# A change to a kernel

A Trainium2 kernel in raw Bass. Each change is traced through the code before it is run; then its result is given, and at the end why.

## The inputs

From the reference program:

~~~python
kernel_name = 'mk_rec_standalone_d1_rec_r8_4cb43b'
~~~

The reference program's inputs, by name, type and shape:

~~~text
r_inputs: float32 [2048, 51, 128]
L0_rec_gru_W: float32 [128, 384]
L0_rec_gru_U: float32 [128, 384]
L0_rec_gru_b: float32 [2, 384]
L0_rec_att_W1: float32 [512, 128]
L0_rec_att_b1: float32 [128]
L0_rec_att_W2: float32 [128, 64]
L0_rec_att_b2: float32 [64]
L0_rec_att_W3: float32 [64, 1]
L0_rec_att_b3: float32 [1]
L0_rec_au_Wu: float32 [128, 128]
L0_rec_au_bu: float32 [128]
L0_rec_au_Uu: float32 [128, 128]
L0_rec_au_Wr: float32 [128, 128]
L0_rec_au_br: float32 [128]
L0_rec_au_Ur: float32 [128, 128]
L0_rec_au_Wc: float32 [128, 128]
L0_rec_au_bc: float32 [128]
L0_rec_au_Uc: float32 [128, 128]
L0_rec_bn_gamma: float32 [256]
L0_rec_bn_beta: float32 [256]
L0_rec_bn_mean: float32 [256]
L0_rec_bn_var: float32 [256]
L0_rec_d_W1: float32 [256, 256]
L0_rec_d_b1: float32 [256]
L0_rec_d_W2: float32 [256, 128]
L0_rec_d_b2: float32 [128]
L0_rec_f_W: float32 [128, 1]
L0_rec_f_b: float32 [1]
~~~

## The kernel

This version passes the check below. Parts that the changes do not touch are left out, as marked.

~~~python
from contextlib import ExitStack
import concourse.bass as bass
from concourse import mybir
ALU = mybir.AluOpType
ACT = mybir.ActivationFunctionType
F32 = mybir.dt.float32
F16 = mybir.dt.float16
I32 = mybir.dt.int32
P = 128
H = P // 2
CH = 512
NC = 4
# ... lines 13 to 15 left out
NEWTON = 4
B_XH, B_A1, B_HH, B_R, B_A2, B_GHH, B_Z, B_GXH = range(8)
B_SCORE, B_GR, B_GU = B_R, B_R, B_Z
B_PAIR = (B_XH, B_A2)
B_R0, B_Z0, B_XH0 = (B_R, B_A2), (B_Z, B_GHH), (B_XH, B_HH)
# ... lines 21 to 27 stand in the diff
    at, out = 0, {}
    for name, n in widths:
        out[name] = slice(at, at + n)
        at += n
# ... lines 32 to 34 left out
PACK_ATT, N_ATT = columns([("W1b", P), ("W1c", P), ("W1a_W1d_W2", 2 * P + H), ("w3", 1),
                           ("b1", 1), ("b2", 1), ("b3", 1)])
PACK_REST, N_REST = columns([("gated", 6 * P), ("b_gated", 3), ("gamma", 2), ("beta", 2), ("mean", 2), ("var", 2),
                             ("D1", 4 * P), ("D2", 2 * P), ("F", 1), ("b_d1", 2), ("b_d2", 1), ("b_f", 1)])
def rec_kernel(nc, xs, pack_gru, pack_state, pack_att, pack_rest, out):
    T = xs.shape[0] - 1
    NB = xs.shape[2]
    assert NB == NC * CH and xs.shape[1] == P
    ITEMS = NC * T
    LAG = 10
    HIST = 3 * NC
    LOOP_LO = 4 * NC
    LOOP_HI = ITEMS - NC
    LAST = ITEMS + LAG + 1
# ... lines 49 to 61 left out
        return low in (FIRST_SCORED, LAST_SCORED) or (low % NC == SCORED % NC and NC <= low - SCORED < ITEMS - NC)
# ... lines 63 to 65 left out
        if isinstance(n, int) and n in (FIRST_SCORED, LAST_SCORED):
# ... lines 67 to 75 left out
    with ExitStack() as ctx:
        def sb(name, shape, dt=F32):
            return ctx.enter_context(nc.sbuf_tensor(name, shape, dt))
        def sem(name):
            return ctx.enter_context(nc.semaphore(name))
# ... lines 81 to 83 left out
        p_rest = sb("p_rest", [P, N_REST])
# ... lines 85 to 94 left out
        bn_t = sb("bn_t", [P, 6, 2])
        x32 = sb("x32", [P, NC, CH])
        x_hi = sb("x_hi", [P, NC, CH], F16)
        x_lo = sb("x_lo", [P, NC, CH], F16)
        h32 = sb("h32", [P, NC, CH])
        h_hi = sb("h_hi", [P, HIST, CH], F16)
        h_lo = sb("h_lo", [P, HIST, CH], F16)
        g32 = sb("g32", [P, NC, CH])
# ... lines 103 to 109 stand in the diff
        t = sb("t", [P, 2, CH])
        hc = sb("hc", [P, 2, CH])
        d = sb("d", [P, 2, CH])
        hn = sb("hn", [P, 2, CH])
        hn_hi = sb("hn_hi", [P, 2, CH], F16)
        hn_lo = sb("hn_lo", [P, 2, CH], F16)
        a1_hi = sb("a1_hi", [P, NC, CH], F16)
        a1_lo = sb("a1_lo", [P, NC, CH], F16)
        a2_hi = sb("a2_hi", [P, 2, CH], F16)
        a2_lo = sb("a2_lo", [P, 2, CH], F16)
        s_rows = sb("s_rows", [P, CH])
        score_rows = nc.dram_tensor("score_rows", (NC, CH), F32, kind="Internal").ap()
        gr = sb("gr", [P, 2, CH])
# ... lines 123 to 129 stand in the diff
        y1 = sb("y1", [P, 2, 2, CH])
        y2p = sb("y2p", [P, 2, CH])
        y2 = sb("y2", [P, 2, CH])
        y = c_news
        ps = ctx.enter_context(nc.psum_tensor("ps", [P, 8, CH], F32))
        gru_b = p_gru[:, PACK_GRU["b"]]
        b_h, b_hs = gru_b[:, 2:3], gru_b[:, 5:6]
        b_gated = p_rest[:, PACK_REST["b_gated"]]
        dw1 = p_rest[:, PACK_REST["D1"]]
        dw2 = p_rest[:, PACK_REST["D2"]].rearrange("p (k m) -> p k m", k=2)
        gru_landed, state_landed = sem("gru_landed"), sem("state_landed")
        att_landed, rest_landed = sem("att_landed"), sem("rest_landed")
        news_landed = [sem(f"news_landed{c}") for c in range(NC)]
        x_landed = [sem(f"x_landed{c}") for c in range(NC)]
        zeroed, warm = sem("zeroed"), sem("warm")
        prep = sem("prep")
        b_ready = sem("b_ready")
        gru_half, gru_split = sem("gru_half"), sem("gru_split")
        state_half, state_split = sem("state_half"), sem("state_split")
        att_half, att_split = sem("att_half"), sem("att_split")
        gated_half, gated_split = sem("gated_half"), sem("gated_split")
        bn_ready = sem("bn_ready")
        news_pe, c_ready = sem("news_pe"), sem("c_ready")
        xhi_ready, xlo_ready = sem("xhi_ready"), sem("xlo_ready")
        r_pe, hh_pe, z_pe, xh_pe = sem("r_pe"), sem("hh_pe"), sem("z_pe"), sem("xh_pe")
        r_ready, z_ready, hc_ready = sem("r_ready"), sem("z_ready"), sem("hc_ready")
        t1_ready, t2_ready = sem("t1_ready"), sem("t2_ready")
        d_ready, e_ready, h_ready = sem("d_ready"), sem("e_ready"), sem("h_ready")
        d_early = sem("d_early")
        hhi_ready, hlo_ready = sem("hhi_ready"), sem("hlo_ready")
        hn_ready, hnhi_ready, hnlo_ready = sem("hn_ready"), sem("hnhi_ready"), sem("hnlo_ready")
        a1_pe, a1p_ready, a1hi_ready, a1lo_ready = sem("a1_pe"), sem("a1p_ready"), sem("a1hi_ready"), sem("a1lo_ready")
        a2_pe, a2p_ready = [sem(f"a2_pe{p}") for p in range(2)], [sem(f"a2p_ready{p}") for p in range(2)]
        a2hi_ready, a2lo_ready = [sem(f"a2hi_ready{p}") for p in range(2)], [sem(f"a2lo_ready{p}") for p in range(2)]
        score_pe, s_ready = sem("score_pe"), sem("s_ready")
        rows_stored, score_landed = sem("rows_stored"), sem("score_landed")
        gr_pe, ghh_pe, gxh_pe, gu_pe = sem("gr_pe"), sem("ghh_pe"), sem("gxh_pe"), sem("gu_pe")
        gr_ready, gu_ready, gc_ready = sem("gr_ready"), sem("gu_ready"), sem("gc_ready")
# ... lines 168 to 176 stand in the diff
        block = ctx.enter_context(nc.Block())
        @block.sync
        def _(sp):
            def load_x(step, c):
                return sp.dma_start(x32[:, c, :], xs[step, :, c * CH:(c + 1) * CH])
            def load_news(c):
                sp.dma_start(news[:, c, :], xs[T, :, c * CH:(c + 1) * CH]).then_inc(news_landed[c], 16)
            sp.dma_start(p_gru[:, :], pack_gru).then_inc(gru_landed, 16)
# ... lines 185 to 187 left out
            sp.dma_start(p_state[:, :], pack_state).then_inc(state_landed, 16)
            sp.dma_start(p_att[:, :], pack_att).then_inc(att_landed, 16)
            load_news(0)
            load_news(1)
            def load_step(step, c):
                sp.wait_ge(xlo_ready, 4 * step + (c - 3))
                load_x(step, c).then_inc(x_landed[c], 16)
            def spread_scores(scored, used, stored):
                sp.wait_ge(s_ready, scored)
                if used is not None:
                    sp.wait_ge(gus_ready, used)
                sp.dma_start(score_rows[:, :], s_rows[0:P:P // NC, :]).then_inc(rows_stored, 16)
                sp.wait_ge(rows_stored, stored)
                sp.dma_start(score[:, :, :], score_rows.partition_broadcast(P)).then_inc(score_landed, 16)
# ... lines 202 to 207 left out
            sp.dma_start(p_rest[:, :], pack_rest).then_inc(rest_landed, 16)
# ... lines 209 to 213 left out
                    spread_scores(NC, None, 16)
            with sp.Fori(4, T) as step:
                for c in range(NC):
# ... lines 217 to 224 stand in the diff
        @block.gpsimd
        def _(pool):
            g = nc.gpsimd
            g.memset(hn_hi[:, 0, :], 0.0).then_inc(warm, 1)
            g.memset(ones[:, :], 1.0).then_inc(zeroed, 1)
            g.memset(g32[:, :, :], 0.0).then_inc(zeroed, 1)
            def state_news(item, count):
                c, k = item % NC, item % 2
                if isinstance(item, int) and item < NC:
                    pool.wait_ge(news_landed[c], 16)
                pool.wait_ge(h_ready, count)
                g.tensor_tensor(hn[:, k, :], h32[:, c, :], news[:, c, :], ALU.mult).then_inc(hn_ready, 1)
            def state_news_low(item, count):
                k = item % 2
                pool.wait_ge(hnhi_ready, count)
                g.tensor_tensor(hn_lo[:, k, :], hn[:, k, :], hn_hi[:, k, :], ALU.subtract).then_inc(hnlo_ready, 1)
            def state_low(item, count):
                c = item % NC
                pool.wait_ge(hhi_ready, count)
                g.tensor_tensor(h_lo[:, item % HIST, :], h32[:, c, :], h_hi[:, item % HIST, :], ALU.subtract).then_inc(hlo_ready, 1)
            def input_low(item, count):
                c = item % NC
                pool.wait_ge(xhi_ready, count)
                g.tensor_tensor(x_lo[:, c, :], x32[:, c, :], x_hi[:, c, :], ALU.subtract).then_inc(xlo_ready, 1)
            def split_state():
# ... lines 250 to 254 left out
                g.tensor_tensor(lo, p_state[:, :], hi, ALU.subtract).then_inc(state_split, 1)
            def early(low):
# ... lines 257 to 260 left out
                if has(low - LAG - 1):
                    gated_share(low - LAG - 1, low - LAG, 4 * NC)
                if has(low - 1):
# ... lines 264 to 273 stand in the diff
            split_state()
            def slot(s0, off):
                low = off + (s0 if isinstance(s0, int) else LOOP_LO)
                def at(lag):
                    return s0 + (off - lag + 1)
                def landed(lag):
                    return 4 * (s0 + (off - lag - (low - lag) % NC)) + 16
                if has(low - LAG - 4) and has(low - LAG - 4 + NC):
                    c = (low - LAG - 4) % NC
                    pool.wait_ge(ghi_ready, at(LAG + 4))
                    g.tensor_tensor(g_lo[:, c, :], g32[:, c, :], g_hi[:, c, :], ALU.subtract).then_inc(glo_ready, 1)
                if has(low - 1):
                    state_news(low - 1, at(1))
                if has(low - LAG - 1):
                    c, k = (low - LAG - 1) % NC, (low - LAG - 1) % 2
                    pool.wait_ge(gu_ready, at(LAG + 1))
                    pool.wait_ge(score_landed, landed(LAG + 1))
                    g.tensor_tensor(gus[:, k, :], gu[:, k, :], score[:, c, :], ALU.mult).then_inc(gus_ready, 1)
# ... lines 292 to 294 left out
                if has(low):
                    c, k = low % NC, low % 2
                    pool.wait_ge(hc_ready, at(0))
                    g.tensor_tensor(d[:, k, :], h32[:, c, :], hc[:, k, :], ALU.subtract).then_inc(d_ready, EARLY + 1 if low == EARLY else 1)
# ... lines 299 to 304 left out
            with pool.Fori(LOOP_LO, LOOP_HI, HIST) as s0:
                for off in range(HIST):
                    slot(s0, off)
            for s in range(LOOP_HI, ITEMS):
                slot(s - s % NC, s % NC)
            def gated_low(item):
                c = item % NC
                pool.wait_ge(ghi_ready, item + 1)
                g.tensor_tensor(g_lo[:, c, :], g32[:, c, :], g_hi[:, c, :], ALU.subtract).then_inc(glo_ready, 1)
            def late(low):
                item = low - LAG
                if low == ITEMS:
                    gated_low(item - 4)
                if low == ITEMS:
# ... lines 319 to 339 stand in the diff
        def _(act):
            a = nc.scalar
            a.dma_start(x32[:, 0, :], xs[0, :, 0:CH]).then_inc(x_landed[0], 16)
            act.wait_ge(zeroed, 1)
            a.activation(spare[:, :], ones[:, 0:1], ACT.Sigmoid)
            def reset_first(c):
                act.wait_ge(r_pe, c + 1)
                a.activation(r[:, c % 2, :], ps[:, B_R0[c % 2], :], ACT.Sigmoid, bias=b_zr[:, 1:2]).then_inc(r_ready, 1)
            def candidate_first(c):
                act.wait_ge(t2_ready, c + 1)
                a.activation(hc[:, c % 2, :], t[:, c % 2, :], ACT.Tanh, bias=b_h).then_inc(hc_ready, 1)
            def update_first(c):
                act.wait_ge(z_pe, c + 1)
                a.activation(ps[:, B_Z0[c % 2], :], ps[:, B_Z0[c % 2], :], ACT.Sigmoid, bias=b_keep[:, 0:1],
                             scale=-1.0).then_inc(z_ready, 1)
            def state_high(item, count):
                act.wait_ge(h_ready, count)
                a.activation(h_hi[:, item % HIST, :], h32[:, item % NC, :], ACT.Copy).then_inc(hhi_ready, 1)
            def state_news_high(item, count):
                act.wait_ge(hn_ready, count)
                a.activation(hn_hi[:, item % 2, :], hn[:, item % 2, :], ACT.Copy).then_inc(hnhi_ready, 1)
# ... lines 361 to 363 left out
            def news_part(c):
                act.wait_ge(news_pe, c + 1)
                a.activation(c_news[:, c, :], ps[:, B_NEWS[c], :], ACT.Identity,
                             bias=p_att[:, PACK_ATT["b1"]]).then_inc(c_ready, 1)
# ... lines 368 to 413 left out
            def relu_2(p, count):
                act.wait_ge(a2_pe[p], count)
                a.activation(ps[:, B_PAIR[p], :], ps[:, B_PAIR[p], :], ACT.Relu, bias=b_att2[:, 0:1],
                             scale=w3_col[:, 3:4]).then_inc(a2p_ready[p], NC)
# ... lines 418 to 420 left out
            def score_rows_of(count, stored, bank=B_SCORE):
# ... lines 422 to 424 left out
                a.activation(s_rows[:, :], ps[:, bank, :], ACT.Sigmoid,
                             bias=p_att[:, PACK_ATT["b3"]]).then_inc(s_ready, NC)
# ... lines 427 to 468 left out
            def slot(s0, off):
# ... lines 470 to 472 left out
                def late(lag):
                    return s0 + (off - lag + 1 - NC)
# ... lines 475 to 498 left out
                if has(low - LAG):
                    act.wait_ge(gu_pe, at(LAG))
                    a.activation(gu[:, (low - LAG) % 2, :], ps[:, B_GU, :], ACT.Sigmoid, bias=b_gated[:, 0:1]).then_inc(gu_ready, 1)
                if has(low + 3):
                    input_high(low + 3, 4 * (s0 + (off + 3 - (low + 3) % NC)) + 16, at(1))
                if has(low):
                    k = low % 2
                    act.wait_ge(t2_ready, at(0))
                    a.activation(hc[:, k, :], t[:, k, :], ACT.Tanh, bias=b_h).then_inc(hc_ready, 1)
                if has(low - LAG - 3) and has(low - LAG - 3 + NC):
                    c = (low - LAG - 3) % NC
                    act.wait_ge(g_ready, at(LAG + 3))
                    a.activation(g_hi[:, c, :], g32[:, c, :], ACT.Copy).then_inc(ghi_ready, 1)
                if has(low - LAG):
                    act.wait_ge(gr_pe, late(LAG))
                    a.activation(gr[:, (low - LAG) % 2, :], ps[:, B_GR, :], ACT.Sigmoid, bias=b_gated[:, 1:2]).then_inc(gr_ready, 1)
                if has(low):
                    act.wait_ge(z_pe, at(0))
                    a.activation(ps[:, B_Z, :], ps[:, B_Z, :], ACT.Sigmoid, bias=b_zr[:, 0:1]).then_inc(z_ready, 1)
            for s in range(NC, EARLY):
                early(s)
            for s in range(EARLY, LOOP_LO):
                slot(s - s % NC, s % NC)
# ... lines 522 to 532 stand in the diff
                    a.activation(y1p[:, c % 2, k, :], ps[:, B_D1[c][k], :], ACT.Identity,
                                 bias=b_d1[:, k:k + 1]).then_inc(y1p_ready, 1)
            def head_2(c):
                act.wait_ge(d2_pe, c + 1)
# ... lines 537 to 547 stand in the diff
                    score_rows_of(scored(low - 1), 4 * scored(low - 1) - 16, late_score_bank(low - 1))
                if pairs_of(low - 1):
                    relu_2(0, ITEMS)
                    high_2(0, ITEMS)
                act.wait_ge(gt2_ready, item - NC)
                a.activation(ps[:, gxh_bank(item - 1), :], gt[:, (item - 1) % 2, :], ACT.Tanh, bias=b_gated[:, 2:3]).then_inc(gc_ready, 1)
                if low == ITEMS:
                    state_high((ITEMS - 1) % HIST, ITEMS)
                if pairs_of(low - 1):
                    relu_2(1, ITEMS)
                    high_2(1, ITEMS)
                if has(low - 2):
                    relu_1_high(low - 2, low - 1)
                if low == ITEMS:
                    state_news_high(ITEMS - 1, ITEMS)
                if has(item):
# ... lines 564 to 594 stand in the diff
            head_2(1)
# ... lines 596 to 603 stand in the diff
            v = nc.vector
            def split(lo, src, half, ready):
                n = src.shape[1] // P
                hi_part = w_hi[:, lo:lo + n, :].rearrange("p k m -> p (k m)")
                lo_part = w_lo[:, lo:lo + n, :].rearrange("p k m -> p (k m)")
                v.tensor_copy(hi_part, src).then_inc(half, 1)
                dve.wait_ge(half, 1)
                v.tensor_tensor(lo_part, src, hi_part, ALU.subtract).then_inc(ready, 1)
            def split_gated_low(k):
# ... lines 613 to 615 left out
                v.tensor_tensor(lo, p_rest[:, PACK_REST["gated"]][:, 3 * k * P:(3 * k + 3) * P], hi, ALU.subtract).then_inc(gated_split, 1)
# ... lines 617 to 620 left out
            def prepare_att_1():
                w1a, w1b, w1c = att_w[:, 0:P], p_att[:, PACK_ATT["W1b"]], p_att[:, PACK_ATT["W1c"]]
                dve.wait_ge(att_landed, 16)
                v.tensor_tensor(w1_news[:, :], w1b, w1c, ALU.add).then_inc(prep, 1)
                v.tensor_tensor(w1a, w1a, w1b, ALU.subtract).then_inc(prep, 1)
# ... lines 626 to 662 left out
            def gated_state(item, count):
                dve.wait_ge(ge_ready, count)
                v.tensor_tensor(g32[:, item % NC, :], g32[:, item % NC, :], ps[:, gxh_bank(item), :], ALU.add).then_inc(g_ready, 1)
            var, scale, shift, u, root = bn_t[:, 0, :], bn_t[:, 4, :], bn_t[:, 5, :], bn_t[:, 1, :], bn_t[:, 2, :]
            def bn_guess():
                v.tensor_scalar(var, p_rest[:, PACK_REST["var"]], BN_EPS, None, ALU.add).then_inc(bn_ready, 1)
                dve.wait_ge(bn_ready, 1)
                v.tensor_scalar(u.bitcast(I32), var.bitcast(I32), 1, None, ALU.logical_shift_right).then_inc(bn_ready, 1)
                dve.wait_ge(bn_ready, 2)
                v.tensor_scalar(root.bitcast(I32), u.bitcast(I32), -1, RSQRT_MAGIC, ALU.mult, ALU.add).then_inc(bn_ready, 1)
            def bn_newton(i):
                dve.wait_ge(bn_ready, 4 * i + 3)
                v.tensor_tensor(u, root, root, ALU.mult).then_inc(bn_ready, 1)
                dve.wait_ge(bn_ready, 4 * i + 4)
                v.tensor_tensor(u, u, var, ALU.mult).then_inc(bn_ready, 1)
                dve.wait_ge(bn_ready, 4 * i + 5)
                v.tensor_scalar(u, u, -0.5, 1.5, ALU.mult, ALU.add).then_inc(bn_ready, 1)
                dve.wait_ge(bn_ready, 4 * i + 6)
                v.tensor_tensor(root, root, u, ALU.mult).then_inc(bn_ready, 1)
            def bn_fold():
                dve.wait_ge(bn_ready, 4 * NEWTON + 3)
                v.tensor_tensor(scale, root, p_rest[:, PACK_REST["gamma"]], ALU.mult).then_inc(bn_ready, 1)
                dve.wait_ge(bn_ready, 4 * NEWTON + 4)
# ... lines 686 to 695 stand in the diff
                    low_2(0, paired(low - 1))
                dve.wait_ge(hh_pe, low - NC + 1)
                dve.wait_ge(r_ready, low + 1)
                v.scalar_tensor_tensor(out=t[:, k, :], in0=ps[:, B_HH, :], scalar=b_hs,
                                       in1=r[:, k, :], op0=ALU.add, op1=ALU.mult).then_inc(t1_ready, NC + 1 if low == NC else 1)
# ... lines 701 to 711 left out
                v.tensor_tensor(t[:, k, :], t[:, k, :], ps[:, B_XH, :], ALU.add).then_inc(t2_ready, 1)
                attention_1_low(item, item + 1)
                dve.wait_ge(hc_ready, low + 1)
                v.tensor_tensor(d[:, k, :], h32[:, low % NC, :], ps[:, B_HC, :], ALU.subtract).then_inc(d_early, 1)
# ... lines 716 to 728 left out
            def slot(s0, off):
# ... lines 730 to 732 left out
                def late(lag):
                    return s0 + (off - lag + 1 - NC)
                if pairs_of(low - 1):
                    low_2(0, paired(s0 + (off - 1)))
# ... lines 737 to 740 left out
                if pairs_of(low - 1):
                    low_2(1, paired(s0 + (off - 1)))
                if has(low):
                    k = low % 2
                    dve.wait_ge(hh_pe, late(0))
                    dve.wait_ge(r_ready, at(0))
                    v.scalar_tensor_tensor(out=t[:, k, :], in0=ps[:, B_HH, :], scalar=b_hs,
                                           in1=r[:, k, :], op0=ALU.add, op1=ALU.mult).then_inc(t1_ready, 1)
                if has(low - LAG - 1):
                    gated_step(low - LAG - 1, at(LAG + 1))
                if has(low):
                    k = low % 2
                    dve.wait_ge(t1_ready, at(0))
                    dve.wait_ge(xh_pe, at(0))
                    v.tensor_tensor(t[:, k, :], t[:, k, :], ps[:, B_XH, :], ALU.add).then_inc(t2_ready, 1)
                if has(low - LAG - 1):
# ... lines 757 to 762 stand in the diff
                    dve.wait_ge(gr_ready, late(LAG))
                    v.tensor_tensor(gt[:, k, :], gr[:, k, :], ps[:, B_GHH, :], ALU.mult).then_inc(gt1_ready, 1)
                if has(low):
                    dve.wait_ge(d_ready, at(0))
                    dve.wait_ge(z_ready, at(0))
                    v.tensor_tensor(ps[:, B_Z, :], d[:, low % 2, :], ps[:, B_Z, :], ALU.mult).then_inc(e_ready, 1)
                if has(low - LAG):
                    k = (low - LAG) % 2
                    dve.wait_ge(gxh_pe, at(LAG))
                    dve.wait_ge(gt1_ready, late(LAG))
                    v.tensor_tensor(gt[:, k, :], gt[:, k, :], ps[:, B_GXH, :], ALU.add).then_inc(gt2_ready, 1)
                if has(low):
                    dve.wait_ge(e_ready, at(0))
                    v.tensor_tensor(h32[:, low % NC, :], hc[:, low % 2, :], ps[:, B_Z, :], ALU.add).then_inc(h_ready, 1)
            dve.wait_ge(gru_landed, 16)
            v.tensor_tensor(b_zr[:, :], gru_b[:, 0:2], gru_b[:, 3:5], ALU.add).then_inc(b_ready, 1)
            split(W_Z, p_gru[:, PACK_GRU["W"]], gru_half, gru_split)
            dve.wait_ge(b_ready, 1)
            v.tensor_scalar(b_keep[:, :], b_zr[:, 0:1], -1.0, None, ALU.mult).then_inc(b_ready, 1)
# ... lines 782 to 818 left out
                slot(s - s % NC, s % NC)
            with dve.Fori(LOOP_LO, LOOP_HI, HIST) as s0:
                for off in range(HIST):
# ... lines 822 to 832 stand in the diff
                    dve.wait_ge(d2_pe, c - 1)
                v.scalar_tensor_tensor(out=y1[:, c % 2, k, :], in0=y1p[:, c % 2, k, :], scalar=LEAKY,
                                       in1=y1p[:, c % 2, k, :], op0=ALU.mult, op1=ALU.max).then_inc(y1_ready, 1)
            def head_2(c):
                dve.wait_ge(y2p_ready, c + 1)
                if c >= 2:
# ... lines 839 to 854 stand in the diff
                    attention_1_news(low - 2, low - 1)
                gated_difference(item - 1, item)
                if pairs_of(low - 1):
# ... lines 858 to 866 stand in the diff
                    k = item % 2
# ... lines 868 to 875 stand in the diff
                    v.tensor_tensor(gt[:, k, :], gt[:, k, :], ps[:, gxh_bank(item), :], ALU.add).then_inc(gt2_ready, 1)
                if low == ITEMS:
# ... lines 878 to 889 stand in the diff
            for k in range(2):
                head_1(2, k)
            head_2(1)
            for k in range(2):
                head_1(3, k)
            head_2(2)
            head_2(3)
        @block.tensor
        def _(pe):
            m = nc.tensor
            def split_product(bank, w, hi, lo, start, stop):
                m.matmul(ps[:, bank, :], w_hi[:, w, :], hi, start=start, stop=False)
                m.matmul(ps[:, bank, :], w_hi[:, w, :], lo, start=False, stop=False)
                return m.matmul(ps[:, bank, :], w_lo[:, w, :], hi, start=False, stop=stop)
            def news_part(c):
# ... lines 905 to 910 left out
                m.matmul(ps[:, B_NEWS[c], :], w1_news[:, :], news[:, c, :], start=True, stop=True).then_inc(news_pe, 1)
# ... lines 912 to 951 left out
            def scores(count, bank=B_SCORE):
                for p in range(2):
                    pe.wait_ge(a2lo_ready[p], count)
                for part in (a2_hi, a2_lo):
                    for p in range(2):
                        done = m.matmul(ps[p * H:(p + 1) * H, bank, :], w3_pair[:, :], part[:, p, :],
                                        start=part is a2_hi, stop=part is a2_lo)
                done.then_inc(score_pe, NC)
            def attention_2(p):
                done = None
                for w, a1 in ((w_hi, a1_hi), (w_lo, a1_hi), (w_hi, a1_lo)):
                    for k in range(2):
                        done = m.matmul(ps[k * H:(k + 1) * H, B_PAIR[p], :], w[:, A_2, 0:H], a1[:, 2 * p + k, :],
# ... lines 965 to 1036 left out
            def slot(s0, off):
# ... lines 1038 to 1040 left out
                def late(lag):
                    return s0 + (off - lag + 1 - NC)
# ... lines 1043 to 1099 left out
                if score_of(low):
                    if gated:
                        pe.wait_ge(gr_ready, late(LAG))
                    elif gru:
                        pe.wait_ge(r_ready, at(0))
                    scores(scored(s0 + off))
                if pairs_of(low):
# ... lines 1107 to 1110 left out
                    pe.wait_ge(a2lo_ready[1], paired(s0 + (off - NC)))
# ... lines 1112 to 1118 left out
                slot(s - s % NC, s % NC)
            with pe.Fori(LOOP_LO, LOOP_HI, HIST) as s0:
                for off in range(HIST):
                    slot(s0, off)
# ... lines 1123 to 1142 stand in the diff
                elif c == 1:
                    pe.wait_ge(g_ready, ITEMS - 1)
                else:
                    pe.wait_ge(y2p_ready, c - 1)
                bank = B_D2[c % 2]
                pe.wait_ge(y1_ready, 2 * c + 2)
                m.matmul(ps[:, bank, :], dw2[:, 0, :], y1[:, c % 2, 0, :], start=True, stop=False)
                m.matmul(ps[:, bank, :], dw2[:, 1, :], y1[:, c % 2, 1, :], start=False, stop=True).then_inc(d2_pe, 1)
# ... lines 1151 to 1160 stand in the diff
            def late(low):
                item = low - LAG
                hg = (h_hi[:, item % HIST, :], h_lo[:, item % HIST, :])
                gg = (g_hi[:, item % NC, :], g_lo[:, item % NC, :])
                if has(low - 2):
                    pe.wait_ge(a1lo_ready, low - 2)
                    attention_1(low - 2, low - 1)
                if low == ITEMS:
                    pe.wait_ge(h_ready, ITEMS)
                else:
                    pe.wait_ge(gu_ready, item)
                split_product(B_GU, GW_U, *hg, start=True, stop=False)
                pe.wait_ge(glo_ready, item - NC + 1)
                split_product(B_GU, GU_U, *gg, start=False, stop=True).then_inc(gu_pe, 1)
                pe.wait_ge(gr_ready, item - NC)
                if score_of(low - 1) and late_score_bank(low - 1) == B_GR:
                    pe.wait_ge(s_ready, scored(low - 1))
                split_product(B_GR, GW_R, *hg, start=True, stop=False)
                split_product(B_GR, GU_R, *gg, start=False, stop=True).then_inc(gr_pe, 1)
                if low == ITEMS + LAG - 2:
                    head_1_state(0)
                pe.wait_ge(gt1_ready, item - NC)
                split_product(B_GHH, GU_C, *gg, start=True, stop=True).then_inc(ghh_pe, 1)
                if low == ITEMS:
                    pe.wait_ge(g_ready, item)
                elif low == ITEMS + 1:
                    pe.wait_ge(t1_ready, ITEMS)
                else:
                    pe.wait_ge(g_ready, item - 1)
                split_product(gxh_bank(item), GW_C, *hg, start=True, stop=True).then_inc(gxh_pe, 1)
                if score_of(low):
                    if late_score_bank(low) == B_GR:
                        pe.wait_ge(gr_ready, item - NC + 1)
                    else:
                        pe.wait_ge(a1lo_ready, ITEMS)
                    scores(scored(low), late_score_bank(low))
                if pairs_of(low):
                    pe.wait_ge(a1lo_ready, low - 1)
# ... lines 1199 to 1204 stand in the diff
                late(s)
            head_1_news(1)
            head_1_state(1)
            head_2(0)
            head_1_news(2)
            head_1_state(2)
            head_1_news(3)
            head_out(0)
            head_2(1)
# ... lines 1214 to 1221 stand in the diff
    import concourse.bacc as bacc
    from concourse.bass_utils import run_bass_kernel_spmd
    w = {k[len("L0_rec_"):]: np.asarray(v) for k, v in inputs.items() if k != "r_inputs"}
    x = np.asarray(inputs["r_inputs"])
    def column(v):
        return v.reshape(-1, P).T
# ... lines 1228 to 1257 left out
~~~

## The check

Each version is built for the chip and then run in the instruction-level simulator with its race detector on. The run must end, and the outputs must be finite and agree with the reference within bounds. A version can fail by a data race, a semaphore race, a deadlock, NaN or inf, wrong values, a read of memory that it has not written, or a refusal by the build. The simulator fills memory that was never written with NaN and refuses most reads of bytes that still belong to an earlier tile.

## Change 1, to the kernel above

~~~diff
--- before.py
+++ after.py
@@ -21,7 +21,8 @@
 B_NEWS = (B_GXH, B_A1, B_XH, B_A2)
 B_HC = B_GHH
 B_D1 = ((B_XH, B_A2), (B_Z, B_GHH), (B_XH, B_A2), (B_Z, B_GHH))
-B_D2, B_F = (B_A1, B_GXH), B_R
+B_D2, B_F = (B_A1, B_GXH), (B_R, B_HH)
+B_SHIFT = B_XH
 W_Z, W_R, W_H, U_Z, U_R, U_H, A_HS, A_HN, A_2, GW_U, GW_R, GW_C, GU_U, GU_R, GU_C = range(15)
 NW = 15
 def columns(widths):
@@ -103,7 +104,8 @@
         g_hi = sb("g_hi", [P, NC, CH], F16)
         g_lo = sb("g_lo", [P, NC, CH], F16)
         news = sb("news", [P, NC, CH])
-        news_bn = sb("news_bn", [P, NC, CH])
+        w_d1 = sb("w_d1", [P, 4 * P])
+        b_d1 = sb("b_d1", [P, 2])
         c_news = sb("c_news", [P, NC, CH])
         score = sb("score", [P, NC, CH])
         r = sb("r", [P, 2, CH])
@@ -123,7 +125,7 @@
         gu = sb("gu", [P, 2, CH])
         gt = sb("gt", [P, 2, CH])
         gus = sb("gus", [P, 2, CH])
-        g_bn, g_bn_hi, g_bn_lo = x32, g_hi, g_lo
+        last_score = h32
         news_hi, news_lo = x_hi, x_lo
         d1_hi, d1_lo = (w[:, W_Z:W_Z + 4, :].rearrange("p k m -> p (k m)") for w in (w_hi, w_lo))
         y1p = sb("y1p", [P, 2, 2, CH])
@@ -168,9 +170,10 @@
         gt1_ready, gt2_ready, gus_ready = sem("gt1_ready"), sem("gt2_ready"), sem("gus_ready")
         gd_ready, ge_ready, g_ready = sem("gd_ready"), sem("ge_ready"), sem("g_ready")
         ghi_ready, glo_ready = sem("ghi_ready"), sem("glo_ready")
-        gbn_ready, gbnhi_ready, gbnlo_ready = sem("gbn_ready"), sem("gbnhi_ready"), sem("gbnlo_ready")
-        nbn_ready, nbnhi_ready, nbnlo_ready = sem("nbn_ready"), sem("nbnhi_ready"), sem("nbnlo_ready")
-        d1_half, d1_split = sem("d1_half"), sem("d1_split")
+        newshi_ready, newslo_ready = sem("newshi_ready"), sem("newslo_ready")
+        d1_scaled, d1_half, d1_split = sem("d1_scaled"), sem("d1_half"), sem("d1_split")
+        shift_pe, b1_ready = sem("shift_pe"), sem("b1_ready")
+        glo_end = sem("glo_end")
         d1_pe, y1p_ready, y1_ready = sem("d1_pe"), sem("y1p_ready"), sem("y1_ready")
         d2_pe, y2p_ready, y2_ready = sem("d2_pe"), sem("y2p_ready"), sem("y2_ready")
         f_pe, y_ready, y_stored = sem("f_pe"), sem("y_ready"), sem("y_stored")
@@ -217,8 +220,14 @@
                     load_step(step, c)
                     if c == 2:
                         spread_scores(4 * step - 8, NC * (step - 3), 16 * step - 32)
-            for step in range(T, T + 3):
+            for step in range(T, T + 2):
                 spread_scores(4 * step - 8, 4 * step - 12, 16 * step - 32)
+            sp.wait_ge(s_ready, ITEMS)
+            sp.wait_ge(score_landed, 16 * (T - 1))
+            sp.dma_start(score_rows[:, :], s_rows[0:P:P // NC, :]).then_inc(rows_stored, 16)
+            sp.wait_ge(rows_stored, 16 * T)
+            sp.wait_ge(hlo_ready, ITEMS)
+            sp.dma_start(last_score[:, :, :], score_rows.partition_broadcast(P)).then_inc(score_landed, 16)
             sp.wait_ge(y_ready, NC)
             sp.dma_start(out, y[0:1, :, :].rearrange("p c n -> p (c n)")).then_inc(y_stored, 16)
             sp.wait_ge(y_stored, 16)
@@ -264,10 +273,10 @@
                     state_news(low - 1, low)
                     state_low(low - 1, low)
                     state_news_low(low - 1, low)
-            def gated_share(item, count, landed):
+            def gated_share(item, count, landed, rows=score):
                 pool.wait_ge(gu_ready, count)
                 pool.wait_ge(score_landed, landed)
-                g.tensor_tensor(gus[:, item % 2, :], gu[:, item % 2, :], score[:, item % NC, :], ALU.mult).then_inc(gus_ready, 1)
+                g.tensor_tensor(gus[:, item % 2, :], gu[:, item % 2, :], rows[:, item % NC, :], ALU.mult).then_inc(gus_ready, 1)
             pool.wait_ge(xlo_ready, LOW_DVE)
             for c in range(LOW_DVE, NC):
                 input_low(c, c + 1)
@@ -319,21 +328,20 @@
                     state_news(ITEMS - 1, ITEMS)
                 if item >= ITEMS - LAG + 2:
                     pool.wait_ge(ge_ready, item - 2)
-                gated_share(item - 1, item, 16 * ((item - 1) // NC + 1))
+                gated_share(item - 1, item, 16 * ((item - 1) // NC + 1), score if item - 1 < ITEMS - NC else last_score)
                 if low == ITEMS:
                     state_news_low(ITEMS - 1, ITEMS)
                     state_low(ITEMS - 1, ITEMS)
                     gated_low(item - 3)
-                elif item - 3 < ITEMS - NC:
+                elif item - 3 < ITEMS - 2:
                     gated_low(item - 3)
-                if low == ITEMS + 1:
+                if ITEMS <= low < ITEMS + NC:
+                    c = low - ITEMS
+                    pool.wait_ge(newshi_ready, c + 1)
+                    g.tensor_tensor(news_lo[:, c, :], news[:, c, :], news_hi[:, c, :], ALU.subtract).then_inc(newslo_ready, 1)
+                if low == ITEMS + NC:
                     pool.wait_ge(d1_half, 1)
-                    g.tensor_tensor(d1_lo, dw1, d1_hi, ALU.subtract).then_inc(d1_split, 1)
-                if ITEMS + 3 <= low < ITEMS + 3 + NC:
-                    c = low - ITEMS - 3
-                    pool.wait_ge(nbn_ready, c + 1)
-                    pool.wait_ge(nbnhi_ready, c + 1)
-                    g.tensor_tensor(news_lo[:, c, :], news_bn[:, c, :], news_hi[:, c, :], ALU.subtract).then_inc(nbnlo_ready, 1)
+                    g.tensor_tensor(d1_lo, w_d1[:, :], d1_hi, ALU.subtract).then_inc(d1_split, 1)
             for s in range(ITEMS, LAST):
                 late(s)
         @block.scalar
@@ -522,11 +530,10 @@
             with act.Fori(LOOP_LO, LOOP_HI, HIST) as s0:
                 for off in range(HIST):
                     slot(s0, off)
-            b_d1, b_d2 = p_rest[:, PACK_REST["b_d1"]], p_rest[:, PACK_REST["b_d2"]]
+            b_d2 = p_rest[:, PACK_REST["b_d2"]]
             b_f = p_rest[0:1, PACK_REST["b_f"]]
             for s in range(LOOP_HI, ITEMS):
                 slot(s - s % NC, s % NC)
-            scale, shift = bn_t[:, 4, :], bn_t[:, 5, :]
             def head_1(c):
                 for k in range(2):
                     act.wait_ge(d1_pe, 2 * c + k + 1)
@@ -537,11 +544,10 @@
                 a.activation(y2p[:, c % 2, :], ps[:, B_D2[c % 2], :], ACT.Identity, bias=b_d2).then_inc(y2p_ready, 1)
             def head_out(c):
                 act.wait_ge(f_pe, c + 1)
-                a.activation(y[0:1, c, :], ps[0:1, B_F, :], ACT.Sigmoid, bias=b_f).then_inc(y_ready, 1)
-            def normalized_high(c):
-                act.wait_ge(g_ready, ITEMS - NC + c + 1)
-                a.activation(g_bn_hi[:, c, :], g32[:, c, :], ACT.Identity, bias=shift[:, 0:1],
-                             scale=scale[:, 0:1]).then_inc(gbnhi_ready, 1)
+                a.activation(y[0:1, c, :], ps[0:1, B_F[c % 2], :], ACT.Sigmoid, bias=b_f).then_inc(y_ready, 1)
+            def gated_high(item):
+                act.wait_ge(g_ready, item + 1)
+                a.activation(g_hi[:, item % NC, :], g32[:, item % NC, :], ACT.Copy).then_inc(ghi_ready, 1)
             def late(low):
                 item = low - LAG
                 if score_of(low - 1):
@@ -564,31 +570,29 @@
                     act.wait_ge(gu_pe, item + 1)
                     act.wait_ge(gus_ready, item - 1)
                     a.activation(gu[:, item % 2, :], ps[:, B_GU, :], ACT.Sigmoid, bias=b_gated[:, 0:1]).then_inc(gu_ready, 1)
-                for high_item in ((item - 3, item - 2) if low == ITEMS else (item - 2,)):
-                    if high_item < ITEMS - NC:
-                        c = high_item % NC
-                        act.wait_ge(g_ready, high_item + 1)
-                        a.activation(g_hi[:, c, :], g32[:, c, :], ACT.Copy).then_inc(ghi_ready, 1)
+                if low == ITEMS:
+                    gated_high(item - 3)
+                if item - 2 < ITEMS - 2:
+                    gated_high(item - 2)
                 if has(item):
                     act.wait_ge(gr_pe, item - NC + 1)
                     a.activation(gr[:, item % 2, :], ps[:, B_GR, :], ACT.Sigmoid, bias=b_gated[:, 1:2]).then_inc(gr_ready, 1)
-                if low == ITEMS:
-                    act.wait_ge(z_pe, ITEMS)
-                    a.activation(d1_hi, dw1, ACT.Copy).then_inc(d1_half, 1)
-                if ITEMS + 2 <= low < ITEMS + 2 + NC:
-                    c = low - ITEMS - 2
+                if ITEMS <= low < ITEMS + NC:
+                    c = low - ITEMS
                     if c == 0:
-                        act.wait_ge(bn_ready, 4 * NEWTON + 6)
-                    a.activation(news_hi[:, c, :], news[:, c, :], ACT.Identity, bias=shift[:, 1:2],
-                                 scale=scale[:, 1:2]).then_inc(nbnhi_ready, 1)
-                if ITEMS <= item + 3:
-                    normalized_high(item + 3 - ITEMS) if item + 3 < ITEMS + NC - 1 else None
+                        act.wait_ge(z_pe, ITEMS)
+                    a.activation(news_hi[:, c, :], news[:, c, :], ACT.Copy).then_inc(newshi_ready, 1)
+                if low == ITEMS + NC:
+                    act.wait_ge(d1_scaled, 2)
+                    a.activation(d1_hi, w_d1[:, :], ACT.Copy).then_inc(d1_half, 1)
             for s in range(ITEMS, ITEMS + LAG):
                 late(s)
+            gated_high(ITEMS - 2)
+            act.wait_ge(b1_ready, 1)
             head_1(0)
             late(ITEMS + LAG)
             head_1(1)
-            normalized_high(3)
+            gated_high(ITEMS - 1)
             head_2(0)
             head_1(2)
             head_out(0)
@@ -596,8 +600,8 @@
             head_1(3)
             head_2(2)
             head_out(1)
+            head_2(3)
             head_out(2)
-            head_2(3)
             head_out(3)
         @block.vector
         def _(dve):
@@ -686,10 +690,13 @@
                 v.tensor_tensor(u, p_rest[:, PACK_REST["mean"]], scale, ALU.mult).then_inc(bn_ready, 1)
                 dve.wait_ge(bn_ready, 4 * NEWTON + 5)
                 v.tensor_tensor(shift, p_rest[:, PACK_REST["beta"]], u, ALU.subtract).then_inc(bn_ready, 1)
-            def bn_news(c):
-                dve.wait_ge(bn_ready, 4 * NEWTON + 6)
-                v.tensor_scalar(news_bn[:, c, :], news[:, c, :], scale[:, 1:2], shift[:, 1:2],
-                                ALU.mult, ALU.add).then_inc(nbn_ready, 1)
+            def scale_d1(k):
+                dve.wait_ge(bn_ready, 4 * NEWTON + 4)
+                half = slice(2 * k * P, 2 * (k + 1) * P)
+                v.tensor_scalar(w_d1[:, half], dw1[:, half], scale[:, k:k + 1], None, ALU.mult).then_inc(d1_scaled, 1)
+            def shift_bias():
+                dve.wait_ge(shift_pe, 1)
+                v.tensor_tensor(b_d1[:, :], p_rest[:, PACK_REST["b_d1"]], ps[:, B_SHIFT, 0:2], ALU.add).then_inc(b1_ready, 1)
             def early(low):
                 k = low % 2
                 if pairs_of(low - 1):
@@ -757,6 +764,11 @@
                     gated_state(low - LAG - 1, at(LAG + 1))
                 if has(low - 2):
                     attention_1_low(low - 2, at(2))
+                if isinstance(s0, int) and low == LOOP_HI:
+                    dve.wait_ge(rest_landed, 16)
+                    bn_guess()
+                if isinstance(s0, int) and low > LOOP_HI:
+                    bn_newton(low - LOOP_HI - 1)
                 if has(low - LAG):
                     k = (low - LAG) % 2
                     dve.wait_ge(ghh_pe, late(LAG))
@@ -822,11 +834,6 @@
                     slot(s0, off)
             for s in range(LOOP_HI, ITEMS):
                 slot(s - s % NC, s % NC)
-                if s == LOOP_HI:
-                    dve.wait_ge(rest_landed, 16)
-                    bn_guess()
-                else:
-                    bn_newton(s - LOOP_HI - 1)
             def head_1(c, k):
                 dve.wait_ge(y1p_ready, 2 * c + k + 1)
                 if c >= 2:
@@ -839,16 +846,11 @@
                     dve.wait_ge(f_pe, c - 1)
                 v.scalar_tensor_tensor(out=y2[:, c % 2, :], in0=y2p[:, c % 2, :], scalar=LEAKY,
                                        in1=y2p[:, c % 2, :], op0=ALU.mult, op1=ALU.max).then_inc(y2_ready, 1)
-            def normalized(c):
-                v.tensor_scalar(g_bn[:, c, :], g32[:, c, :], scale[:, 0:1], shift[:, 0:1],
-                                ALU.mult, ALU.add).then_inc(gbn_ready, 1)
-            def normalized_low(c):
-                dve.wait_ge(gbn_ready, c + 1)
-                dve.wait_ge(gbnhi_ready, c + 1)
-                v.tensor_tensor(g_bn_lo[:, c, :], g_bn[:, c, :], g_bn_hi[:, c, :], ALU.subtract).then_inc(gbnlo_ready, 1)
+            def gated_low(item):
+                dve.wait_ge(ghi_ready, item + 1)
+                v.tensor_tensor(g_lo[:, item % NC, :], g32[:, item % NC, :], g_hi[:, item % NC, :], ALU.subtract).then_inc(glo_end, 1)
             def late(low):
                 item = low - LAG
-                done = item - 1 - (ITEMS - NC)
                 if pairs_of(low - 1):
                     low_2(0, ITEMS)
                 if has(low - 2):
@@ -858,9 +860,6 @@
                     low_2(1, ITEMS)
                 gated_step(item - 1, item)
                 gated_state(item - 1, item)
-                if done >= 0:
-                    dve.wait_ge(g_ready, item)
-                    normalized(done)
                 if has(low - 2):
                     attention_1_low(low - 2, low - 1)
                 if has(item):
@@ -868,8 +867,6 @@
                     dve.wait_ge(ghh_pe, item - NC + 1)
                     dve.wait_ge(gr_ready, item - NC + 1)
                     v.tensor_tensor(gt[:, k, :], gr[:, k, :], ps[:, B_GHH, :], ALU.mult).then_inc(gt1_ready, 1)
-                if done >= 0:
-                    normalized_low(done)
                 if has(item):
                     dve.wait_ge(gxh_pe, item + 1)
                     dve.wait_ge(gt1_ready, item - NC + 1)
@@ -878,12 +875,17 @@
                     bn_newton(NEWTON - 1)
                 if low == ITEMS + 1:
                     bn_fold()
-                if ITEMS + 2 <= low < ITEMS + 2 + NC:
-                    bn_news(low - ITEMS - 2)
-            for s in range(ITEMS, LAST):
+                if low in (ITEMS + 2, ITEMS + 3):
+                    scale_d1(low - ITEMS - 2)
+                if low == ITEMS + 4:
+                    shift_bias()
+            for s in range(ITEMS, ITEMS + LAG):
                 late(s)
+            gated_low(ITEMS - 2)
             for k in range(2):
                 head_1(0, k)
+            late(ITEMS + LAG)
+            gated_low(ITEMS - 1)
             for k in range(2):
                 head_1(1, k)
             head_2(0)
@@ -1123,20 +1125,23 @@
             def head_1_news(c):
                 if c == 0:
                     pe.wait_ge(d1_split, 1)
-                    pe.wait_ge(a2lo_ready[0], ITEMS)
                     pe.wait_ge(a2lo_ready[1], ITEMS)
+                    pe.wait_ge(b1_ready, 1)
                 elif c == 1:
                     pe.wait_ge(gu_ready, ITEMS)
                     pe.wait_ge(gt1_ready, ITEMS - NC)
                 else:
                     pe.wait_ge(y1p_ready, 2 * (c - 2) + 2)
-                pe.wait_ge(nbnlo_ready, c + 1)
+                pe.wait_ge(newslo_ready, c + 1)
                 for k in range(2):
                     split_product(B_D1[c][k], W_Z + 2 + k, news_hi[:, c, :], news_lo[:, c, :], start=True, stop=False)
             def head_1_state(c):
-                pe.wait_ge(gbnlo_ready, c + 1)
+                if c < 2:
+                    pe.wait_ge(glo_ready, ITEMS - NC + c + 1)
+                else:
+                    pe.wait_ge(glo_end, c - 1)
                 for k in range(2):
-                    split_product(B_D1[c][k], W_Z + k, g_bn_hi[:, c, :], g_bn_lo[:, c, :], start=False, stop=True).then_inc(d1_pe, 1)
+                    split_product(B_D1[c][k], W_Z + k, g_hi[:, c, :], g_lo[:, c, :], start=False, stop=True).then_inc(d1_pe, 1)
             def head_2(c):
                 if c == 0:
                     pe.wait_ge(s_ready, ITEMS)
@@ -1151,10 +1156,12 @@
             def head_out(c):
                 if c == 0:
                     pe.wait_ge(gr_ready, ITEMS - NC)
+                elif c == 1:
+                    pe.wait_ge(g_ready, ITEMS)
                 else:
-                    pe.wait_ge(y_ready, c)
+                    pe.wait_ge(y_ready, c - 1)
                 pe.wait_ge(y2_ready, c + 1)
-                m.matmul(ps[0:1, B_F, :], p_rest[:, PACK_REST["F"]], y2[:, c % 2, :],
+                m.matmul(ps[0:1, B_F[c % 2], :], p_rest[:, PACK_REST["F"]], y2[:, c % 2, :],
                          start=True, stop=True).then_inc(f_pe, 1)
             for s in range(LOOP_HI, ITEMS):
                 slot(s - s % NC, s % NC)
@@ -1199,6 +1206,14 @@
                     attention_2(0)
                     pe.wait_ge(a2lo_ready[1], paired(low - NC))
                     attention_2(1)
+                if low == ITEMS + 3:
+                    pe.wait_ge(bn_ready, 4 * NEWTON + 6)
+                    pe.wait_ge(a2lo_ready[0], ITEMS)
+                    for k in range(2):
+                        for part in range(2):
+                            done = m.matmul(ps[:, B_SHIFT, k:k + 1], dw1[:, (2 * part + k) * P:(2 * part + k + 1) * P],
+                                            bn_t[:, 5, part:part + 1], start=part == 0, stop=part == 1)
+                    done.then_inc(shift_pe, 1)
                 if low == ITEMS + LAG - 4:
                     head_1_news(0)
             for s in range(ITEMS, ITEMS + LAG):
@@ -1214,8 +1229,8 @@
             head_1_state(3)
             head_2(2)
             head_out(1)
+            head_2(3)
             head_out(2)
-            head_2(3)
             head_out(3)
 def kernel(**inputs):
     import numpy as np
~~~

### Trace

1. Hunks in order.
- Constants: `B_F` becomes `(B_R, B_HH)`; new `B_SHIFT = B_XH`.
- SBUF: `news_bn` (8192 B per partition) goes; `w_d1` (2048 B) and `b_d1` (8 B) come. `last_score = h32`; the `g_bn` aliases go.
- Semaphores: eight removed, eight added.
- Sync: the last score broadcast goes into `h32`.
- Pool: `gated_share` takes `rows`; `gated_low` runs to item ITEMS-3; `news_lo` is made at ITEMS..ITEMS+3; `d1_lo` at ITEMS+4.
- Scalar: raw `news_hi`, `g_hi` for the last items, `d1_hi` from `w_d1`, tail order.
- Vector: `scale_d1`, `shift_bias`, `gated_low` for two items, batch-norm steps moved into `slot`.
- Tensor: new waits, two accumulation groups of N=1 into bank `B_XH`, two output banks, tail order.

2. Algebra of the fold. Old: D1 applied to scale·x+shift, plus b. New: `w_d1` scales columns 0..2P by `scale[:, 0:1]` and 2P..4P by `scale[:, 1:2]`. State products use `W_Z + k`, news products `W_Z + 2 + k`, and the old code used scale column 0 for state and 1 for news. The shift product takes `dw1` block `2*part+k` with `bn_t[:, 5, part:part+1]`, the same order. `b_d1` adds columns 0:2 of the bank. For k=1 `start` clears written-bits across the bank, but column 0 is already finished, and the Trainium skill's PSUM page says only bits, not data, are cleared. The values agree.

3. Batch-norm counts. Guess gives 3, four Newton rounds give 19, fold gives 20, 21, 22. `scale` is the increment to 20 = `4*NEWTON + 4`, waited by `scale_d1`. PE waits 22 = `4*NEWTON + 6`. In `slot`, with integer `s0`, low = LOOP_HI guesses and LOOP_HI+1..+3 run rounds 0..2; late(ITEMS) runs round 3; ITEMS+1 folds; ITEMS+2 and +3 scale. The prologue calls have low < LOOP_LO, so nothing is run twice. Closed.

4. Does the DMA into `h32` overtake a reader? Last Pool steps at low=ITEMS: `state_news` reads `h32`; scalar waits `hn_ready`; Pool's `state_news_low` waits `hnhi_ready`, so that read has finished; then `state_low` waits `hhi_ready` (scalar's read) and raises `hlo_ready` to ITEMS. The `d` subtractions precede `h_ready`. Sync's `wait_ge(hlo_ready, ITEMS)` therefore covers the printed readers, without depending on Pool issue order.

5. Counts of the broadcast. The landing at step S is 16·S-32; step T+1 gives 16T-16, the new tail gives 16T. Sync waits `score_landed` 16·(T-1) before rewriting `score_rows`, so the earlier broadcast has finished reading it, and no two transfers share the semaphore in flight. Group ITEMS-8..ITEMS-5 stays in `score`; items at or above ITEMS-NC read `last_score` and wait 16T. The new tail need not wait for `gus_ready`, because it no longer overwrites `score`. Closed.

6. Raw news into `x_hi`/`x_lo`, two trips earlier than before. Scalar has waited `t2_ready` for item ITEMS-1 (which needs `xh_pe`), `r_pe` through its slot, and waits `z_pe` ITEMS before c=0. The input products are all done. Pool writes `x_lo` only after `newshi_ready`, inheriting that. `d1_hi` covers W_Z, W_R, W_H, U_Z and now comes at ITEMS+4, after the same wait. Closed.

7. Is bank `B_XH` free at ITEMS+3? It also holds pair 0. The last pair products follow `wait_ge(a1lo_ready, low - 1)`; ITEMS of these exist, so the last pair trip is ITEMS+1, and `relu_2`, `high_2`, `low_2` run at ITEMS+2. PE's `wait_ge(a2lo_ready[0], ITEMS)` orders those accesses. The vector read is ordered by `shift_pe`, and `head_1_news(0)` at ITEMS+6 waits `b1_ready`, so the next write follows the read. The dropped `a2lo_ready[0]` wait there is met at ITEMS+3 on the same engine. `gxh_bank` is left out; the wait on `t1_ready` suggests it alternates `B_GXH` with `B_HH`.

8. Output banks. `head_out(0)` in `B_R` waits `gr_ready` ITEMS-NC, its final value under the late offset. `head_out(1)` in `B_HH` waits `g_ready` ITEMS, so a gated candidate in that bank has been consumed. For c=2,3 `y_ready` c-1 means output c-2 has been read. `y2` reuse waits `f_pe` c-1. Closed.

9. Gated splits. Scalar makes items ITEMS-13 and ITEMS-12 at low=ITEMS, then one per trip up to ITEMS-3 at ITEMS+9, then ITEMS-2 and ITEMS-1 separately: `ghi_ready` rises in item order. Pool ends with ITEMS-3 at ITEMS+10; vector does ITEMS-2 and ITEMS-1 on `glo_end`. The head waits `glo_ready` ITEMS-3 and ITEMS-2, then `glo_end` 1 and 2, matching c=0..3. Overwriting `g_hi`/`g_lo` for item i follows `g_ready` i+1, which follows the gu, gr and ghh products of item i. Closed.

10. Does `head_1_state(0)` at PE low ITEMS+8 deadlock? It needs `gated_low(ITEMS-4)`, which Pool runs at ITEMS+9 after `gated_share(ITEMS-2)`. That needs `gu_ready` ITEMS-1, from `gu_pe` ITEMS-1, issued at PE ITEMS+8 before the head. `ghi_ready` ITEMS-3 comes from scalar at ITEMS+8 before its `gr` step; `g_ready` ITEMS-3 from vector at ITEMS+7. `ge_ready` ITEMS-3 is also from ITEMS+7. Nothing there needs PE's later work. Closed.

11. Middle trips. Pool at ITEMS+4 waits `d1_half`; scalar waits `d1_scaled` 2 from vector ITEMS+3. Vector's late(ITEMS+4) needs only `gus` from Pool, issued before that Pool wait. PE at ITEMS+3 waits `a2lo_ready[0]` from vector ITEMS+2. At ITEMS+c Pool waits `newshi_ready`, behind scalar's `gr_pe` of the same trip, whose `glo_ready` was met on Pool earlier. No cycle.

12. Tail. Scalar: `gated_high(ITEMS-2)`, head_1(0), late(ITEMS+10), head_1(1), `gated_high(ITEMS-1)`. Vector after late(ITEMS+9): `gated_low(ITEMS-2)`, head_1(0), late(ITEMS+10), `gated_low(ITEMS-1)`, which waits scalar past head_1(1). That needs PE state(1), whose `glo_ready` ITEMS-2 comes from Pool, not vector. PE head_2(0) needs `y1_ready` 2, already done. PE state(2) needs `glo_end` 1, done. `head_out(0)` needs vector's head_2(0), after `y2p_ready` 1. State(3) needs `glo_end` 2. head_2(3) before head_out(2) is consistent on PE and scalar, with `y2p_ready` 2 and `y1_ready` 8 met. The tail ends.

13. Legality and first writers. `shift_bias` has one PSUM input and lies on vector; Pool touches only SBUF. The N=1 fp32 matmuls have 128 partitions within one bank; the Trainium skill states no lower limit on N. `w_d1` is written under `d1_scaled` 2 before scalar and, via `d1_half`, Pool read it; `b_d1` is read after `b1_ready`. SBUF shrinks.

14. Weighing: no printed line gives a failure. The riskiest access is the broadcast into `h32`, closed by `sp.wait_ge(hlo_ready, ITEMS)`; the shift bank is next, closed by `a2lo_ready[0]` and `b1_ready`. What remains uncertain is the left-out `gxh_bank` and `late_score_bank`. The forecast is a pass.

Verdict before the run: it passes the check (chance of passing: 84 in 100).

### Result

The version passed the check.

## Why change 1 passed

A near version failed with a semaphore race:

~~~text
SemaphoreRace: PE (I-4787) waits for semaphore $177 glo_ready >= 198, which can be met by Pool (I-712) (incremented it to 198) and also by DVE (I-2739) (incremented it to 199): on hardware the wait may pass after either.
~~~

From that version to this one:

~~~diff
--- before.py
+++ after.py
@@ -174,4 +174,5 @@
         d1_scaled, d1_half, d1_split = sem("d1_scaled"), sem("d1_half"), sem("d1_split")
         shift_pe, b1_ready = sem("shift_pe"), sem("b1_ready")
+        glo_end = sem("glo_end")
         d1_pe, y1p_ready, y1_ready = sem("d1_pe"), sem("y1p_ready"), sem("y1_ready")
         d2_pe, y2p_ready, y2_ready = sem("d2_pe"), sem("y2p_ready"), sem("y2_ready")
@@ -530,5 +531,5 @@
                 for off in range(HIST):
                     slot(s0, off)
-            b_d1, b_d2 = p_rest[:, PACK_REST["b_d1"]], p_rest[:, PACK_REST["b_d2"]]
+            b_d2 = p_rest[:, PACK_REST["b_d2"]]
             b_f = p_rest[0:1, PACK_REST["b_f"]]
             for s in range(LOOP_HI, ITEMS):
@@ -848,5 +849,5 @@
             def gated_low(item):
                 dve.wait_ge(ghi_ready, item + 1)
-                v.tensor_tensor(g_lo[:, item % NC, :], g32[:, item % NC, :], g_hi[:, item % NC, :], ALU.subtract).then_inc(glo_ready, 1)
+                v.tensor_tensor(g_lo[:, item % NC, :], g32[:, item % NC, :], g_hi[:, item % NC, :], ALU.subtract).then_inc(glo_end, 1)
             def late(low):
                 item = low - LAG
@@ -1136,5 +1137,8 @@
                     split_product(B_D1[c][k], W_Z + 2 + k, news_hi[:, c, :], news_lo[:, c, :], start=True, stop=False)
             def head_1_state(c):
-                pe.wait_ge(glo_ready, ITEMS - NC + c + 1)
+                if c < 2:
+                    pe.wait_ge(glo_ready, ITEMS - NC + c + 1)
+                else:
+                    pe.wait_ge(glo_end, c - 1)
                 for k in range(2):
                     split_product(B_D1[c][k], W_Z + k, g_hi[:, c, :], g_lo[:, c, :], start=False, stop=True).then_inc(d1_pe, 1)
~~~

The easiest place to break is the count that frees `head_1_state(1)`. The last two gated splits run on vector, while Pool now makes item ITEMS-3. In the near version both engines raised `glo_ready`, and PE waited for ITEMS-NC+c+1. The message's 198 with a multiple of four for ITEMS gives c=1 and ITEMS=200: Pool (I-712) raises it to 198 for item 197, DVE (I-2739) to 199 for item 198.

Nothing orders that pair. Vector's `gated_low(ITEMS - 2)` waits only for `ghi_ready`, and it is issued before `late(ITEMS + LAG)`. Pool's item 197 comes in its own last trip, after `gated_share`. If vector goes first, its increment makes 198 while Pool's `g_lo` slot 1 is unwritten. The message shows the rule: an increment that a wait does not count, but that can meet it in place of a counted one, must be ordered after the wait or after the increments that it counts.

Here vector uses `.then_inc(glo_end, 1)` and PE uses `pe.wait_ge(glo_end, c - 1)` for c=2,3. Each counter then has one producing engine: `glo_ready` ends at 198 on Pool, and `glo_end` counts 1, 2 on vector. In the kernel before the change the printed `glo_ready` increments were all on Pool, and the head used `gbnlo_ready`.

On a chip. No chip run of this version is shown, and a pass in the simulator leaves that open.

The trace in hindsight. The forecast was right. Step 9 decided it, matching Pool's last item ITEMS-3 with `glo_ready` ITEMS-2 and vector's two items with `glo_end` 1 and 2. It checked the counts but never asked whether one shared counter would be ambiguous, the fault shown by the near run. Step 1 is false where it says "eight removed, eight added": `d1_half` and `d1_split` stay, so six names go and six come. Step 6 is false in part: "two trips earlier" holds for `news_hi`, but Pool's `news_lo` moved three trips, from ITEMS+3 to ITEMS. Step 7 guessed that `gxh_bank` alternates `B_GXH` with `B_HH`, and step 8 leaned on it; step 11 leaned on the left-out `gated_step`. The pass settles the bank doubt for the simulator only.

To carry over. When the last splits of a stream move to another engine, check whether both engines raise the semaphore the consumer waits on; where an increment that the wait does not count is ordered neither after the wait nor after the increments that it counts, give the moved ones their own semaphore.
